# DLRM tower: embedding gathers, pairwise dot products and a three-layer MLP

A Trainium2 kernel in raw Bass, and a series of changes to it. Each change is traced through the code, then its result is given.

Pool gathers embedding rows into an eight-slot ring; for batches 1 and 2 the last four fields come instead from one-hot matmuls against tables held in SBUF. In a loop over 59 of the 60 row pairs PE transposes rows into `xt_ps`, multiplies gram pairs into `gram_ps` and runs the MLP of batches 0 to 2 at steps given by `TURN`; the last pair is transposed in the loop's last step, and the last grams and batch 3's MLP follow the loop. DVE and ACT share the copies out of PSUM: a unit of eight tiles goes into `slots`, where DVE's `take_upper` selects entries, and is then spread into `z`. Each engine has its own instruction stream, and counting semaphores such as `gram_ready`, `blocks_ready`, `slots_ready` and `z_dve` order them. The lists `GRAMS`, `ENDED`, `TURN` and `HOTS`, computed on the host, fix the step at which each engine does each piece.

## The inputs

The reference program's inputs, by name, type and shape:

~~~text
dense_ctx: float32 [512, 16]
ids: int32 [512, 32]
tbl_0: float32 [12500, 256]
tbl_1: float32 [1250, 256]
tbl_2: float32 [12500, 256]
tbl_3: float32 [1000, 256]
tbl_4: float32 [12500, 256]
tbl_5: float32 [1250, 256]
tbl_6: float32 [1250, 256]
tbl_7: float32 [1250, 256]
tbl_8: float32 [1250, 256]
tbl_9: float32 [12500, 256]
tbl_10: float32 [12500, 256]
tbl_11: float32 [1250, 256]
tbl_12: float32 [1000, 256]
tbl_13: float32 [1000, 256]
tbl_14: float32 [1250, 256]
tbl_15: float32 [1250, 256]
tbl_16: float32 [12500, 256]
tbl_17: float32 [12500, 256]
tbl_18: float32 [1250, 256]
tbl_19: float32 [1000, 256]
tbl_20: float32 [12500, 256]
tbl_21: float32 [1250, 256]
tbl_22: float32 [1250, 256]
tbl_23: float32 [1250, 256]
tbl_24: float32 [1000, 256]
tbl_25: float32 [1250, 256]
tbl_26: float32 [1250, 256]
tbl_27: float32 [1250, 256]
tbl_28: float32 [1000, 256]
tbl_29: float32 [1000, 256]
tbl_30: float32 [1000, 256]
tbl_31: float32 [1250, 256]
W_top1: float32 [512, 512]
b_top1: float32 [512]
W_top2: float32 [512, 256]
b_top2: float32 [256]
W_top3: float32 [256, 1]
~~~

## The kernel

This version passes the check below.

~~~python
from contextlib import ExitStack
import concourse.bass as bass
import numpy as np
from concourse import mybir
F32 = mybir.dt.float32
I32 = mybir.dt.int32
ALU = mybir.AluOpType
ACT = mybir.ActivationFunctionType
P = 128
B = 512
F = 32
D = 256
KD = D // P
CTX = 16
H1, H2 = 512, 256
KH1, KH2 = H1 // P, H2 // P
J = P // F
TILES = B // J
UNIT = 8
UNITS = TILES // UNIT
GRAM_PAIRS = TILES // 2
RING = 8
XT_RING = 8
S = F // 2
Q = 4
MM = S // Q
N = 128
WARM = 14
FIRST = 4
BATCHES = 4
BT = TILES // BATCHES
HOT = (1, 2)
LAST = BATCHES - 1
HOT_ROWS = (1000, 1000, 1000, 1250)
HF = len(HOT_ROWS)
HOT_FIELD = F - HF
CHUNKS = [-(-r // P) for r in HOT_ROWS]
CHUNK_AT = [sum(CHUNKS[:f]) for f in range(HF)]
MOST = max(CHUNKS)
def chunk_rows(f, c):
    return min(P, HOT_ROWS[f] - P * c)
A = 4
GATHERS = HOT_FIELD // A
PAIR = [p for b in range(BATCHES)
        for p in ([(b, v, i) for v in range(2) for i in range(GATHERS)] if b in HOT
                  else [(b, t) for t in range(BT // 2)])]
PAIRS = len(PAIR)
LAST_PAIR = PAIRS - 1
PLAIN = [p for p in range(PAIRS) if PAIR[p][0] not in HOT]
def gram_of(p):
    b, t = PAIR[p]
    return BT // 2 * b + t
def pairs_before(q):
    b, t = divmod(q, BT // 2)
    return PAIR.index((b, t // UNIT, GATHERS - 1) if b in HOT else (b, t)) + 1
APART = 2
RELU1, LAYER2, RELU2, LAYER3, KEEP = 4, 5, 6, 7, 8
GRAMS, TURN = [], []
def layer_passes(step):
    return sum({LAYER2: 16, LAYER3: 4}.get(step - t, 10 if 0 <= step - t < 4 else 0) for t in TURN)
for step in range(PAIRS):
    at = sum(map(len, GRAMS))
    due = [q for q in range(at, GRAM_PAIRS) if pairs_before(q) <= step]
    most = 2 if layer_passes(step) < 10 else 1 if layer_passes(step) < 16 else 0
    GRAMS.append(due[:most if len(due) >= UNIT or PAIR[step][0] not in HOT else min(most, 1)])
    TURN += [step + APART for q in GRAMS[step] if q % (BT // 2) == BT // 2 - 1]
ENDED = [[q // 4 for q in GRAMS[step] if q % 4 == 3] for step in range(PAIRS)]
SHARE = 22
HOT_FROM = 6
def passes(step):
    return 4 + 8 * len(GRAMS[step]) + layer_passes(step)
HOT_LIST = [(HF * h + f, k, c) for h in range(len(HOT)) for f in range(HF) for k in range(KD) for c in range(CHUNKS[f])]
HOTS, at = [], 0
for step in range(PAIRS):
    many = max(0, (SHARE - passes(step)) // 2) if step >= HOT_FROM else 0
    HOTS.append(HOT_LIST[at:at + many])
    at += len(HOTS[-1])
HOT_BEGINS = {f: min(s for s in range(PAIRS) if any(x[0] == f for x in HOTS[s])) for f in range(HF * len(HOT))}
HOT_ENDS = {f: max(s for s in range(PAIRS) if any(x[0] == f for x in HOTS[s])) for f in range(HF * len(HOT))}
LAST_UNIT = UNITS - 1
CELLS = [(j, q) for j in range(J) for q in range(Q)]
DVE_CELLS, ACT_CELLS = CELLS[:9], CELLS[9:]
LAST_CELLS = [CELLS[:7], CELLS[7:13], CELLS[13:]]
LANE = np.arange(F)[:, None]
SLOT = np.arange(S)[None, :]
TAKES_UPPER = np.where(LANE < S, LANE >= SLOT, LANE - S < SLOT)
def samples(batch):
    return slice(batch * N, (batch + 1) * N)
def dlrm_tower(nc, table, ids, eye, takes_upper, ctx_t, w1z, w1c, b1, w2, b2, w3, y):
    with ExitStack() as stack:
        def sbuf(name, shape, dt=F32):
            return stack.enter_context(nc.sbuf_tensor(name, shape, dt))
        def psum(name, shape):
            return stack.enter_context(nc.psum_tensor(name, shape, F32))
        def sem(name):
            return stack.enter_context(nc.semaphore(name))
        ids_sb = sbuf("ids_sb", [P, B // J + 1], I32)
        row_number = sbuf("row_number", [P, B // J], I32)
        rows = sbuf("rows", [P, RING, D])
        identity = sbuf("identity", [P, P])
        b1_sb = sbuf("b1_sb", [P, KH1])
        b2_sb = sbuf("b2_sb", [P, KH2])
        w3_sb = sbuf("w3_sb", [P, KH2])
        upper_sb = sbuf("upper_sb", [P, UNIT, S], I32)
        row_number_t = sbuf("row_number_t", [P, len(HOT), F], I32)
        hot_number = sbuf("hot_number", [P, len(HOT), J, GATHERS], I32)
        ids_bc = sbuf("ids_bc", [P, J, HF, B // J + 1], I32)
        table_row = sbuf("table_row", [P, MOST], I32)
        hot_table = sbuf("hot_table", [P, sum(CHUNKS), D])
        one_hot = sbuf("one_hot", [P, 2, MOST, J, F])
        hot_xt = sbuf("hot_xt", [P, len(HOT), J, KD, F, F])
        xt = sbuf("xt", [P, XT_RING, 2, KD, P])
        slots = sbuf("slots", [P, 2, UNIT, F])
        z = sbuf("z", [P, MM, B])
        ctx_sb = sbuf("ctx_sb", [P, B])
        w1c_sb = sbuf("w1c_sb", [P, H1])
        w1z_sb = sbuf("w1z_sb", [P, MM, H1])
        w2_sb = sbuf("w2_sb", [P, KH1, H2])
        h1_sb = sbuf("h1_sb", [P, KH1, N])
        h2_sb = sbuf("h2_sb", [P, KH2, N])
        y_sb = sbuf("y_sb", [1, B])
        xt_ps = [psum(f"xt_ps{i}", [P, 2, KD, P]) for i in range(2)]
        gram_ps = [psum(f"gram_ps{i}", [P, UNIT, J, F]) for i in range(2)]
        mlp_ps = psum("mlp_ps", [P, 4, N])
        hot_ps = psum("hot_ps", [P, 2, J, KD, F])
        ids_loaded = sem("ids_loaded")
        identity_loaded = sem("identity_loaded")
        upper_loaded = sem("upper_loaded")
        ctx_loaded = sem("ctx_loaded")
        ctx_cleared = sem("ctx_cleared")
        w1_loaded = sem("w1_loaded")
        b1_loaded = sem("b1_loaded")
        b2_loaded = sem("b2_loaded")
        w3_loaded = sem("w3_loaded")
        w2_loaded = sem("w2_loaded")
        ids_bc_loaded = sem("ids_bc_loaded")
        hot_loaded = [sem(f"hot_table{f}_loaded") for f in range(HF)]
        table_rows = sem("table_rows")
        one_hot_ready = sem("one_hot_ready")
        hot_done = sem("hot_fields_done")
        hot_copied = sem("hot_field_pairs_copied")
        turned = sem("row_numbers_turned")
        hot_numbered = sem("hot_numbered")
        numbered = sem("numbered")
        rows_landed = [sem(f"rows_landed{i}") for i in range(RING)]
        transposed = sem("pairs_transposed")
        xt_ready = [sem("xt_even_ready"), sem("xt_odd_ready")]
        last_xt_ready = [sem("xt_126_ready"), sem("xt_127_ready")]
        gram_ready = sem("gram_pairs_ready")
        blocks_ready = sem("blocks_ready")
        last_blocks_ready = sem("last_blocks_ready")
        slots_ready = sem("slots_ready")
        z_dve = sem("z_dve")
        z_act = sem("z_act")
        z_pool = sem("z_pool")
        h1_done = sem("h1_done")
        h1_ready = sem("h1_ready")
        h2_done = sem("h2_done")
        h2_ready = sem("h2_ready")
        y_done = sem("y_done")
        y_ready = sem("y_ready")
        y_stored = sem("y_stored")
        def h1_ps(batch, n):
            if batch == LAST and n == 1:
                return xt_ps[1][:, 0, 0, :]
            if batch == LAST and n > 1:
                return gram_ps[0][:, UNIT // 2 * (n - 2)].rearrange("p j f -> p (j f)")
            return mlp_ps[:, n, :]
        def tile_ps(n):
            if n == 2 * PAIRS - 1:
                return hot_ps[:, 0].rearrange("p j k f -> p (j k f)").rearrange("p (k s) -> p k s", k=KD)
            return xt_ps[n // 2 % 2][:, n % 2]
        def product_ps(t):
            if t >= TILES - 2:
                return xt_ps[0][:, 1, t % 2, :]
            return gram_ps[t // UNIT % 2][:, t % UNIT].rearrange("p j f -> p (j f)")
        def h2_ps(batch, n):
            if batch == LAST and n == 1:
                return hot_ps[:, 0].rearrange("p j k f -> p (j k f)")[:, 0:N]
            return mlp_ps[:, 2 + n, :]
        def y_ps(batch):
            return mlp_ps[0:1, 0, :]
        def hot_place(pair):
            h, f = divmod(2 * pair, HF)
            return hot_xt[:, h, :, :, :, HOT_FIELD + f:HOT_FIELD + f + 2].rearrange("p j k s f -> p f (j k) s")
        block = stack.enter_context(nc.Block())
        @block.sync
        def _(sp):
            sp.dma_start(ids_sb[:], ids).then_inc(ids_loaded, 16)
            sp.dma_start(identity[:], eye).then_inc(identity_loaded, 16)
            def load_table(f):
                at = table.shape[0] - sum(HOT_ROWS[f:])
                full = HOT_ROWS[f] // P
                held = hot_table[:, CHUNK_AT[f]:CHUNK_AT[f + 1] if f + 1 < HF else sum(CHUNKS), :]
                sp.dma_start(held[:, 0:full, :], table[at:at + P * full, :].rearrange("(c p) d -> p c d", p=P)
                             ).then_inc(hot_loaded[f], 16)
                sp.dma_start(held[0:chunk_rows(f, full), full, :], table[at + P * full:at + HOT_ROWS[f], :]
                             ).then_inc(hot_loaded[f], 16)
            sp.wait_ge(transposed, 1)
            sp.dma_start(upper_sb[:], takes_upper).then_inc(upper_loaded, 16)
            sp.dma_start(ids_bc[:], ids.rearrange("(j f) t -> j f t", f=F)[None, :, HOT_FIELD:F, :]
                         .broadcast_to(ids_bc.shape)).then_inc(ids_bc_loaded, 16)
            load_table(0)
            sp.wait_ge(transposed, 3)
            load_table(1)
            sp.wait_ge(ctx_cleared, 1)
            sp.dma_start(ctx_sb[0:CTX, :], ctx_t).then_inc(ctx_loaded, 16)
            sp.dma_start(w1c_sb[0:CTX, :], w1c).then_inc(ctx_loaded, 16)
            sp.wait_ge(transposed, 6)
            load_table(2)
            sp.dma_start(w1z_sb[:], w1z).then_inc(w1_loaded, 16)
            sp.wait_ge(transposed, 9)
            load_table(3)
            sp.dma_start(b1_sb[:], b1).then_inc(b1_loaded, 16)
            sp.dma_start(w2_sb[:], w2.rearrange("(k p) n -> p k n", p=P)).then_inc(w2_loaded, 16)
            sp.dma_start(b2_sb[:], b2).then_inc(b2_loaded, 16)
            sp.dma_start(w3_sb[:], w3).then_inc(w3_loaded, 16)
            sp.wait_ge(y_ready, LAST + 1)
            sp.dma_start(y.rearrange("b o -> o b"), y_sb[:]).then_inc(y_stored, 16)
            sp.wait_ge(y_stored, 16)
        def spread(engine, copy, cells, done, u):
            engine.wait_ge(slots_ready, u + 1 if u < LAST_UNIT else u + 2)
            b, v = divmod(u, BT // UNIT)
            for j, q in cells:
                held = slots[F * j:F * j + F, u % 2, :, 0:S].rearrange("p g (m q) -> p m g q", q=Q)
                if b in HOT:
                    to = z[F * q:F * q + F, :, samples(b)].rearrange("p m (g j v) -> p m g j v", j=J, v=J)[:, :, :, j, v]
                else:
                    to = z[F * q:F * q + F].rearrange("p m (g j) -> p m g j", j=J)[:, :, UNIT * u:UNIT * (u + 1), j]
                last = copy(to, held[:, :, :, q])
            last.then_inc(done, 1)
        @block.gpsimd
        def _(pool):
            nc.gpsimd.iota(table_row[:], [[P, MOST]], base=0, channel_multiplier=1).then_inc(table_rows, 1)
            def gather(n, numbers):
                nc.gpsimd.indirect_dma_start(
                    rows[:, n % RING, :], None, table, bass.IndirectOffsetOnAxis(ap=numbers, axis=0),
                ).then_inc(rows_landed[n % RING], 16)
            for p in range(PAIRS):
                if p in (0, FIRST // 2):
                    pool.wait_ge(numbered, 1 if p == 0 else 2)
                if p >= RING // 2:
                    pool.wait_ge(transposed, p - RING // 2 + 1)
                b = PAIR[p][0]
                if b in HOT:
                    pool.wait_ge(hot_numbered, 1)
                for n in range(2):
                    if b in HOT:
                        v, i = PAIR[p][1:]
                        gather(2 * p + n, hot_number[:, HOT.index(b), 2 * v + n, i:i + 1])
                    else:
                        t = BT * b + 2 * PAIR[p][1] + n
                        gather(2 * p + n, row_number[:, t:t + 1])
            pool.wait_ge(transposed, PAIRS + 1)
            spread(pool, nc.gpsimd.tensor_copy, CELLS, z_pool, LAST_UNIT - 1)
            spread(pool, nc.gpsimd.tensor_copy, LAST_CELLS[2], z_pool, LAST_UNIT)
        def copy_pair(engine, copy, p):
            engine.wait_ge(transposed, p + 1)
            if PAIR[p][0] in HOT:
                b, v, i = PAIR[p]
                to = hot_xt[:, HOT.index(b), 2 * v:2 * v + 2, :, :, A * i:A * (i + 1)].rearrange("p j k s a -> p (j k) a s")
                held = xt_ps[p % 2][:].rearrange("p n k (a s) -> p (n k) a s", a=A)
                copy(to, held).then_inc(xt_ready[p % 2], 1)
                return
            place = PLAIN.index(p)
            if place >= XT_RING:
                engine.wait_ge(gram_ready, gram_of(PLAIN[place - XT_RING]) + 1)
            copy(xt[:, place % XT_RING], xt_ps[p % 2][:]).then_inc(xt_ready[p % 2], 1)
        LAST_PLACE = len(PLAIN) - 1
        def copy_last(engine, copy, i):
            engine.wait_ge(gram_ready, gram_of(PLAIN[LAST_PLACE - XT_RING]) + 1)
            engine.wait_ge(transposed, LAST_PAIR + 1 + i)
            copy(xt[:, LAST_PLACE % XT_RING, i], tile_ps(2 * LAST_PAIR + i)).then_inc(last_xt_ready[i], 1)
        def take_blocks(engine, copy, quadrants, u, tiles, pairs, done):
            engine.wait_ge(gram_ready, pairs)
            if u >= 2:
                engine.wait_ge(z_dve, u - 1)
                engine.wait_ge(z_act, u - 1)
            for j in quadrants:
                held = gram_ps[u % 2][F * j:F * j + F, tiles, j, :]
                if pairs == GRAM_PAIRS:
                    held = xt_ps[0][F * j:F * j + F, 1].rearrange("p g (j f) -> p g j f", j=J)[:, :, j, :]
                last = copy(slots[F * j:F * j + F, u % 2, tiles, :], held)
            last.then_inc(done, 1)
        ALL, FIRST_SIX, LAST_TWO = slice(0, UNIT), slice(0, UNIT - 2), slice(UNIT - 2, UNIT)
        @block.vector
        def _(dve):
            def take_upper(u, tiles, taken, times):
                dve.wait_ge(upper_loaded, 16)
                dve.wait_ge(taken, times)
                nc.vector.copy_predicated(slots[:, u % 2, tiles, 0:S], upper_sb[:, tiles, :],
                                          slots[:, u % 2, tiles, S:F]).then_inc(slots_ready, 1)
            def relu2(batch, n):
                dve.wait_ge(b2_loaded, 16)
                dve.wait_ge(h2_done, batch * KH2 + (n + 1 if batch == LAST else KH2))
                nc.vector.tensor_scalar(h2_sb[:, n, 0:N], h2_ps(batch, n), b2_sb[:, n:n + 1], 0.0,
                                        ALU.add, ALU.max).then_inc(h2_ready, 1)
            def keep_y(batch):
                dve.wait_ge(y_done, batch + 1)
                nc.vector.tensor_copy(y_sb[0:1, samples(batch)], y_ps(batch)).then_inc(y_ready, 1)
            def unit(u):
                take_blocks(dve, nc.vector.tensor_copy, (0, 1), u, ALL, UNIT // 2 * (u + 1), blocks_ready)
                take_upper(u, ALL, blocks_ready, 2 * (u + 1))
                if u < LAST_UNIT - 1:
                    spread(dve, nc.vector.tensor_copy, DVE_CELLS, z_dve, u)
            dve.wait_ge(ids_loaded, 16)
            for tiles in (slice(0, FIRST), slice(FIRST, TILES)):
                some = ids_sb[:, tiles]
                nc.vector.tensor_tensor(row_number[:, tiles], some, ids_sb[:, TILES:TILES + 1].broadcast_to(some.shape),
                                        ALU.add).then_inc(numbered, 1)
            nc.vector.memset(ctx_sb[:], 0.0)
            nc.vector.memset(w1c_sb[:], 0.0).then_inc(ctx_cleared, 1)
            dve.wait_ge(numbered, 2)
            for h, b in enumerate(HOT):
                done = nc.vector.transpose(row_number_t[:, h, :], row_number[:, BT * b:BT * (b + 1)])
            done.then_inc(turned, 1)
            dve.wait_ge(turned, 1)
            for a in range(A):
                for j in range(J):
                    done = nc.vector.tensor_copy(hot_number[F * a:F * a + F, :, j, :],
                                                 row_number_t[F * j:F * j + F, :, a:HOT_FIELD:A])
            done.then_inc(hot_numbered, 1)
            def mark(field):
                h, f = divmod(field, HF)
                c = CHUNKS[f]
                if field == 0:
                    dve.wait_ge(ids_bc_loaded, 16)
                    dve.wait_ge(table_rows, 1)
                if field >= 2:
                    dve.wait_ge(hot_done, field - 1)
                to = one_hot[:, field % 2, 0:c]
                number = ids_bc[:, :, f, BT * HOT[h]:BT * (HOT[h] + 1)]
                nc.vector.tensor_tensor(to, number[:, None].broadcast_to(to.shape),
                                        table_row[:, 0:c, None, None].broadcast_to(to.shape),
                                        ALU.is_equal).then_inc(one_hot_ready, 1)
            for p in range(LAST_PAIR):
                if p % 2 == 0:
                    copy_pair(dve, nc.vector.tensor_copy, p)
                for u in ENDED[p]:
                    unit(u)
                for field in HOT_BEGINS:
                    if p == (HOT_ENDS[field - 2] + 1 if field >= 2 else HOT_FROM - 2):
                        mark(field)
                for batch in range(LAST):
                    if p == TURN[batch] + RELU2:
                        for n in range(KH2):
                            relu2(batch, n)
                    if p == TURN[batch] + KEEP:
                        keep_y(batch)
            copy_last(dve, nc.vector.tensor_copy, 1)
            for batch in range(LAST):
                if TURN[batch] + KEEP >= LAST_PAIR:
                    keep_y(batch)
            take_blocks(dve, nc.vector.tensor_copy, (0, 1), LAST_UNIT, FIRST_SIX, GRAM_PAIRS - 1, blocks_ready)
            take_upper(LAST_UNIT, FIRST_SIX, blocks_ready, 2 * UNITS)
            take_blocks(dve, nc.vector.tensor_copy, (0, 1), LAST_UNIT, LAST_TWO, GRAM_PAIRS, last_blocks_ready)
            take_upper(LAST_UNIT, LAST_TWO, last_blocks_ready, 2)
            spread(dve, nc.vector.tensor_copy, LAST_CELLS[0], z_dve, LAST_UNIT)
            for n in range(KH2):
                relu2(LAST, n)
            keep_y(LAST)
        @block.scalar
        def _(act):
            def relu1(batch, n):
                act.wait_ge(b1_loaded, 16)
                act.wait_ge(h1_done, batch * KH1 + (n + 1 if batch == LAST else KH1))
                nc.scalar.activation(h1_sb[:, n, 0:N], h1_ps(batch, n), ACT.Relu,
                                     bias=b1_sb[:, n:n + 1]).then_inc(h1_ready, 1)
            def copy_hot(pair):
                act.wait_ge(hot_done, 2 * (pair + 1))
                nc.scalar.copy(hot_place(pair), hot_ps[:].rearrange("p f j k s -> p f (j k) s")).then_inc(hot_copied, 1)
            for p in range(LAST_PAIR):
                for pair in range(HF * len(HOT) // 2):
                    if p == HOT_ENDS[2 * pair + 1] + 1:
                        copy_hot(pair)
                for u in ENDED[p]:
                    take_blocks(act, nc.scalar.copy, (2, 3), u, ALL, UNIT // 2 * (u + 1), blocks_ready)
                if p % 2 == 1:
                    copy_pair(act, nc.scalar.copy, p)
                for u in ENDED[p - 1] if p else []:
                    if u < LAST_UNIT - 1:
                        spread(act, nc.scalar.copy, ACT_CELLS, z_act, u)
                for batch in range(LAST):
                    if p == TURN[batch] + RELU1:
                        for n in range(KH1):
                            relu1(batch, n)
            copy_last(act, nc.scalar.copy, 0)
            act.wait_ge(slots_ready, LAST_UNIT)
            take_blocks(act, nc.scalar.copy, (2, 3), LAST_UNIT, FIRST_SIX, GRAM_PAIRS - 1, blocks_ready)
            take_blocks(act, nc.scalar.copy, (2, 3), LAST_UNIT, LAST_TWO, GRAM_PAIRS, last_blocks_ready)
            spread(act, nc.scalar.copy, LAST_CELLS[1], z_act, LAST_UNIT)
            for n in range(KH1):
                relu1(LAST, n)
        @block.tensor
        def _(pe):
            def transpose(n):
                pe.wait_ge(rows_landed[n % RING], 16 * (n // RING + 1))
                for k in range(KD):
                    done = nc.tensor.transpose(tile_ps(n)[:, k, :], rows[:, n % RING, k * P:(k + 1) * P], identity[:])
                return done
            def transposes(p):
                if p >= 2:
                    pe.wait_ge(xt_ready[p % 2], p // 2)
                transpose(2 * p)
                transpose(2 * p + 1).then_inc(transposed, 1)
            def last_transposes():
                pe.wait_ge(xt_ready[1], LAST_PAIR // 2)
                transpose(2 * LAST_PAIR).then_inc(transposed, 1)
                pe.wait_ge(hot_copied, HF * len(HOT) // 2)
                transpose(2 * LAST_PAIR + 1).then_inc(transposed, 1)
            def product(t):
                b, rest = divmod(t, BT)
                for k in range(KD):
                    if b in HOT:
                        v, g = divmod(rest, UNIT)
                        x = hot_xt[:, HOT.index(b), v, k, J * g:J * (g + 1), :].rearrange("p s f -> p (s f)")
                    else:
                        x = xt[:, PLAIN.index(PAIR.index((b, rest // 2))) % XT_RING, t % 2, k, :]
                    done = nc.tensor.matmul(product_ps(t), x, x, start=(k == 0), stop=(k == KD - 1))
                return done
            def hot(field, k, c):
                h, f = divmod(field, HF)
                if k == 0 and c == 0:
                    if h == 0:
                        pe.wait_ge(hot_loaded[f], 32)
                    pe.wait_ge(one_hot_ready, field + 1)
                    if field >= 2 and field % 2 == 0:
                        pe.wait_ge(hot_copied, field // 2)
                r = chunk_rows(f, c)
                done = nc.tensor.matmul(hot_ps[:, field % 2, :, k, :], hot_table[0:r, CHUNK_AT[f] + c, k * P:(k + 1) * P],
                                        one_hot[0:r, field % 2, c], start=(c == 0), stop=(c == CHUNKS[f] - 1))
                if k == KD - 1 and c == CHUNKS[f] - 1:
                    done.then_inc(hot_done, 1)
            def gram(q):
                u = q // 4
                last = pairs_before(q) - 1
                if q // (BT // 2) in HOT:
                    if q % UNIT == 0:
                        pe.wait_ge(xt_ready[0], last // 2 + 1)
                        pe.wait_ge(xt_ready[1], (last + 1) // 2)
                        pe.wait_ge(hot_copied, HF // 2 * (HOT.index(q // (BT // 2)) + 1))
                else:
                    pe.wait_ge(xt_ready[last % 2], last // 2 + 1)
                if q % 4 == 0 and u >= 2:
                    pe.wait_ge(blocks_ready, 2 * (u - 1))
                product(2 * q)
                product(2 * q + 1).then_inc(gram_ready, 1)
            def last_gram():
                pe.wait_ge(last_xt_ready[0], 1)
                product(TILES - 2)
                pe.wait_ge(last_xt_ready[1], 1)
                product(TILES - 1).then_inc(gram_ready, 1)
            def context(batch, n):
                pe.wait_ge(ctx_loaded, 32)
                if batch and n == 0:
                    pe.wait_ge(y_ready, batch)
                nc.tensor.matmul(h1_ps(batch, n), w1c_sb[:, n * P:(n + 1) * P], ctx_sb[:, samples(batch)],
                                 start=True, stop=False)
            def z_complete(batch):
                pe.wait_ge(w1_loaded, 16)
                units = BT // UNIT * (batch + 1) - (batch == LAST)
                pe.wait_ge(z_dve, units)
                pe.wait_ge(z_act, units)
                if batch == LAST:
                    pe.wait_ge(z_pool, 2)
            def layer1(batch, n):
                for m in range(MM):
                    done = nc.tensor.matmul(h1_ps(batch, n), w1z_sb[:, m, n * P:(n + 1) * P], z[:, m, samples(batch)],
                                            start=False, stop=(m == MM - 1))
                done.then_inc(h1_done, 1)
            def layer2(batch, n, chunks):
                pe.wait_ge(w2_loaded, 16)
                for k in chunks:
                    pe.wait_ge(h1_ready, batch * KH1 + (k + 1))
                    last = nc.tensor.matmul(h2_ps(batch, n), w2_sb[:, k, n * P:(n + 1) * P],
                                            h1_sb[:, k, 0:N], start=(k == 0), stop=(k == KH1 - 1))
                    if k == KH1 - 1:
                        last.then_inc(h2_done, 1)
            def layer3(batch):
                pe.wait_ge(w3_loaded, 16)
                for k in range(KH2):
                    pe.wait_ge(h2_ready, batch * KH2 + (k + 1 if batch == LAST else KH2))
                    last = nc.tensor.matmul(y_ps(batch), w3_sb[:, k:k + 1], h2_sb[:, k, 0:N], start=(k == 0),
                                            stop=(k == KH2 - 1))
                last.then_inc(y_done, 1)
            pe.wait_ge(identity_loaded, 16)
            for p in range(LAST_PAIR):
                transposes(p)
                if p == LAST_PAIR - 1:
                    last_transposes()
                for q in GRAMS[p]:
                    gram(q)
                for batch in range(LAST):
                    n = p - TURN[batch]
                    if 0 <= n < KH1:
                        if n == 0:
                            z_complete(batch)
                        context(batch, n)
                        layer1(batch, n)
                    if n == LAYER2:
                        pe.wait_ge(h1_ready, batch * KH1 + KH1)
                        for i in range(KH2):
                            layer2(batch, i, range(KH1))
                    if n == LAYER3:
                        layer3(batch)
                for field, k, c in HOTS[p]:
                    hot(field, k, c)
            for q in range(sum(map(len, GRAMS[:LAST_PAIR])), GRAM_PAIRS - 1):
                gram(q)
            last_gram()
            pe.wait_ge(last_xt_ready[0], 1)
            pe.wait_ge(last_xt_ready[1], 1)
            pe.wait_ge(blocks_ready, 2 * LAST_UNIT)
            for n in range(KH1):
                context(LAST, n)
            for _ in range(WARM):
                nc.tensor.transpose(hot_ps[:, 1].rearrange("p j k f -> p (j k f)")[:, 0:N], identity[:], identity[:])
            z_complete(LAST)
            layer1(LAST, 0)
            for k in range(KH1):
                if k + 1 < KH1:
                    layer1(LAST, k + 1)
                for n in range(KH2):
                    layer2(LAST, n, [k])
            layer3(LAST)
def kernel(**inputs):
    import concourse.bacc as bacc
    from concourse.bass_utils import run_bass_kernel_spmd
    tables = [np.asarray(inputs[f"tbl_{f}"]) for f in range(F)]
    first_row = np.concatenate([[0], np.cumsum([t.shape[0] for t in tables])[:-1]]).astype(np.int32)
    w1 = np.asarray(inputs["W_top1"])
    pair_row = np.zeros((F, F), np.int64)
    pair_row[np.triu_indices(F, k=1)] = np.arange(F * (F - 1) // 2)
    w1z = np.zeros((P, MM, H1), w1.dtype)
    for lane in range(F):
        for slot in range(S):
            other = slot + S * int(TAKES_UPPER[lane, slot])
            if lane != other and not (lane >= S and other == lane - S):
                w1z[F * (slot % Q) + lane, slot // Q] = w1[pair_row[min(lane, other), max(lane, other)]]
    arrays = {
        "table": np.concatenate(tables),
        "ids": np.concatenate([np.asarray(inputs["ids"]).reshape(B // J, P).T, np.tile(first_row, J)[:, None]], axis=1),
        "eye": np.eye(P, dtype=np.float32),
        "takes_upper": np.repeat(np.tile(TAKES_UPPER.astype(np.int32), (J, 1))[:, None, :], UNIT, axis=1),
        "ctx_t": np.ascontiguousarray(np.asarray(inputs["dense_ctx"]).T),
        "w1z": w1z,
        "w1c": np.ascontiguousarray(w1[F * (F - 1) // 2:]),
        "b1": np.ascontiguousarray(np.asarray(inputs["b_top1"]).reshape(KH1, P).T),
        "w2": np.asarray(inputs["W_top2"]),
        "b2": np.ascontiguousarray(np.asarray(inputs["b_top2"]).reshape(KH2, P).T),
        "w3": np.ascontiguousarray(np.asarray(inputs["W_top3"]).reshape(KH2, P).T),
    }
    nc = bacc.Bacc("TRN2", target_bir_lowering=False, num_devices=1)
    drams = [nc.dram_tensor(f"in_{name}", a.shape, mybir.dt.from_np(a.dtype), kind="ExternalInput").ap()
             for name, a in arrays.items()]
    y = nc.dram_tensor("out_y", (B, 1), F32, kind="ExternalOutput").ap()
    dlrm_tower(nc, *drams, y)
    result = run_bass_kernel_spmd(nc, [{f"in_{name}": a for name, a in arrays.items()}], core_ids=[0])
    return result.results[0]["out_y"]
~~~

## The check

Each version is built for the chip and then run in the instruction-level simulator with its race detector on. The run must end, and the outputs must be finite and agree with the reference within bounds. A version can fail by a data race (a PSUM bank conflict among them), a semaphore race, a deadlock, NaN or inf, wrong values, a read of memory that it has not written, or a refusal by the build. The simulator fills memory that was never written with NaN and refuses most reads of bytes that still belong to an earlier tile.

## Change 1, to the kernel above

~~~diff
--- before.py
+++ after.py
@@ -53,22 +53,24 @@
 def pairs_before(q):
     b, t = divmod(q, BT // 2)
     return PAIR.index((b, t // UNIT, GATHERS - 1) if b in HOT else (b, t)) + 1
-APART = 2
-RELU1, LAYER2, RELU2, LAYER3, KEEP = 4, 5, 6, 7, 8
-GRAMS, TURN = [], []
-def layer_passes(step):
-    return sum({LAYER2: 16, LAYER3: 4}.get(step - t, 10 if 0 <= step - t < 4 else 0) for t in TURN)
+GRAMS = []
 for step in range(PAIRS):
     at = sum(map(len, GRAMS))
     due = [q for q in range(at, GRAM_PAIRS) if pairs_before(q) <= step]
-    most = 2 if layer_passes(step) < 10 else 1 if layer_passes(step) < 16 else 0
-    GRAMS.append(due[:most if len(due) >= UNIT or PAIR[step][0] not in HOT else min(most, 1)])
-    TURN += [step + APART for q in GRAMS[step] if q % (BT // 2) == BT // 2 - 1]
+    GRAMS.append(due[:2] if len(due) >= UNIT or (len(due) > 1 and PAIR[step][0] not in HOT) else due[:1])
+STEP = {q: step for step in range(PAIRS) for q in GRAMS[step]}
 ENDED = [[q // 4 for q in GRAMS[step] if q % 4 == 3] for step in range(PAIRS)]
+TURN = []
+for b in range(LAST):
+    step = STEP[BT // 2 * b + BT // 2 - 1] + 2
+    while max(map(len, GRAMS[step:step + 4])) > 1:
+        step += 1
+    TURN.append(step)
 SHARE = 22
 HOT_FROM = 6
 def passes(step):
-    return 4 + 8 * len(GRAMS[step]) + layer_passes(step)
+    layers = [{4: 16, 5: 4}.get(step - t, 10 if 0 <= step - t < 4 else 0) for t in TURN]
+    return 4 + 8 * len(GRAMS[step]) + sum(layers)
 HOT_LIST = [(HF * h + f, k, c) for h in range(len(HOT)) for f in range(HF) for k in range(KD) for c in range(CHUNKS[f])]
 HOTS, at = [], 0
 for step in range(PAIRS):
@@ -161,18 +163,18 @@
         y_ready = sem("y_ready")
         y_stored = sem("y_stored")
         def h1_ps(batch, n):
-            if batch == LAST and n == 1:
-                return xt_ps[1][:, 0, 0, :]
-            if batch == LAST and n > 1:
+            if batch == LAST and n < 2:
+                return xt_ps[n][:, 0, 0, :]
+            if batch == LAST:
                 return gram_ps[0][:, UNIT // 2 * (n - 2)].rearrange("p j f -> p (j f)")
-            return mlp_ps[:, n, :]
+            return mlp_ps[:, n % 2, :]
         def tile_ps(n):
             if n == 2 * PAIRS - 1:
                 return hot_ps[:, 0].rearrange("p j k f -> p (j k f)").rearrange("p (k s) -> p k s", k=KD)
             return xt_ps[n // 2 % 2][:, n % 2]
         def product_ps(t):
             if t >= TILES - 2:
-                return xt_ps[0][:, 1, t % 2, :]
+                return mlp_ps[:, t % 2, :]
             return gram_ps[t // UNIT % 2][:, t % UNIT].rearrange("p j f -> p (j f)")
         def h2_ps(batch, n):
             if batch == LAST and n == 1:
@@ -279,7 +281,7 @@
             for j in quadrants:
                 held = gram_ps[u % 2][F * j:F * j + F, tiles, j, :]
                 if pairs == GRAM_PAIRS:
-                    held = xt_ps[0][F * j:F * j + F, 1].rearrange("p g (j f) -> p g j f", j=J)[:, :, j, :]
+                    held = mlp_ps[F * j:F * j + F, 0:2, :].rearrange("p g (j f) -> p g j f", j=J)[:, :, j, :]
                 last = copy(slots[F * j:F * j + F, u % 2, tiles, :], held)
             last.then_inc(done, 1)
         ALL, FIRST_SIX, LAST_TWO = slice(0, UNIT), slice(0, UNIT - 2), slice(UNIT - 2, UNIT)
@@ -342,15 +344,12 @@
                     if p == (HOT_ENDS[field - 2] + 1 if field >= 2 else HOT_FROM - 2):
                         mark(field)
                 for batch in range(LAST):
-                    if p == TURN[batch] + RELU2:
+                    if p == TURN[batch] + KH1:
                         for n in range(KH2):
                             relu2(batch, n)
-                    if p == TURN[batch] + KEEP:
+                    if p == TURN[batch] + KH1 + 1:
                         keep_y(batch)
             copy_last(dve, nc.vector.tensor_copy, 1)
-            for batch in range(LAST):
-                if TURN[batch] + KEEP >= LAST_PAIR:
-                    keep_y(batch)
             take_blocks(dve, nc.vector.tensor_copy, (0, 1), LAST_UNIT, FIRST_SIX, GRAM_PAIRS - 1, blocks_ready)
             take_upper(LAST_UNIT, FIRST_SIX, blocks_ready, 2 * UNITS)
             take_blocks(dve, nc.vector.tensor_copy, (0, 1), LAST_UNIT, LAST_TWO, GRAM_PAIRS, last_blocks_ready)
@@ -363,7 +362,7 @@
         def _(act):
             def relu1(batch, n):
                 act.wait_ge(b1_loaded, 16)
-                act.wait_ge(h1_done, batch * KH1 + (n + 1 if batch == LAST else KH1))
+                act.wait_ge(h1_done, batch * KH1 + (n + 1))
                 nc.scalar.activation(h1_sb[:, n, 0:N], h1_ps(batch, n), ACT.Relu,
                                      bias=b1_sb[:, n:n + 1]).then_inc(h1_ready, 1)
             def copy_hot(pair):
@@ -381,11 +380,9 @@
                     if u < LAST_UNIT - 1:
                         spread(act, nc.scalar.copy, ACT_CELLS, z_act, u)
                 for batch in range(LAST):
-                    if p == TURN[batch] + RELU1:
-                        for n in range(KH1):
-                            relu1(batch, n)
+                    if TURN[batch] <= p < TURN[batch] + KH1:
+                        relu1(batch, p - TURN[batch])
             copy_last(act, nc.scalar.copy, 0)
-            act.wait_ge(slots_ready, LAST_UNIT)
             take_blocks(act, nc.scalar.copy, (2, 3), LAST_UNIT, FIRST_SIX, GRAM_PAIRS - 1, blocks_ready)
             take_blocks(act, nc.scalar.copy, (2, 3), LAST_UNIT, LAST_TWO, GRAM_PAIRS, last_blocks_ready)
             spread(act, nc.scalar.copy, LAST_CELLS[1], z_act, LAST_UNIT)
@@ -446,6 +443,7 @@
                 product(2 * q)
                 product(2 * q + 1).then_inc(gram_ready, 1)
             def last_gram():
+                pe.wait_ge(y_ready, LAST)
                 pe.wait_ge(last_xt_ready[0], 1)
                 product(TILES - 2)
                 pe.wait_ge(last_xt_ready[1], 1)
@@ -495,18 +493,19 @@
                     if 0 <= n < KH1:
                         if n == 0:
                             z_complete(batch)
+                        if n:
+                            pe.wait_ge(h1_ready, batch * KH1 + n)
                         context(batch, n)
                         layer1(batch, n)
-                    if n == LAYER2:
+                    if n == KH1:
                         pe.wait_ge(h1_ready, batch * KH1 + KH1)
                         for i in range(KH2):
                             layer2(batch, i, range(KH1))
-                    if n == LAYER3:
+                    if n == KH1 + 1:
                         layer3(batch)
                 for field, k, c in HOTS[p]:
                     hot(field, k, c)
-            for q in range(sum(map(len, GRAMS[:LAST_PAIR])), GRAM_PAIRS - 1):
-                gram(q)
+            gram(GRAM_PAIRS - 2)
             last_gram()
             pe.wait_ge(last_xt_ready[0], 1)
             pe.wait_ge(last_xt_ready[1], 1)
~~~

The change fixes the gram schedule before the MLP steps, gives layer 1 two alternating parts of `mlp_ps`, moves the last two products there, and drops ACT's wait on `slots_ready`. Two things are to be checked: whether `blocks_ready` reaches `take_upper`'s count for each unit only after both engines' copies of that unit, and whether each part of `mlp_ps` is read before it is overwritten.

Each unit adds two to `blocks_ready`, one from DVE and one from ACT, and `take_upper` of unit u waits for 2(u + 1). ACT's `spread` of u waits for `slots_ready` at u + 1, and units end at least two steps apart (45, 47, 49), so up to unit 13 ACT spreads u before it copies u + 1. Unit 14, spread by Pool, ends at step 56. `gram(GRAM_PAIRS - 2)` needs `xt_ready[0]` at 30, from DVE's `copy_pair` of pair 58, which DVE issues after passing its wait for 30. ACT's copy of unit 15 needs `gram_ready` at 63, so it follows that wait.

Layer 1 writes part n % 2 of `mlp_ps`, and before n = 1, 2, 3 PE waits for `h1_ready` at batch * KH1 + n, so every earlier chunk has been read. Layer 2 waits for all four chunks. Layer 3's result in part 0 is kept before the next `context`, by `y_ready`. `TURN` is 18, 38, 51, so every early `keep_y` is in the loop, and `last_gram` waits for `y_ready` at 3 before it takes parts 0 and 1. Batch 3's layer 3 reuses part 0 only after `z_complete(LAST)`, behind the copies of both products.

Verdict: it passes the check.

Result: the version passed the check.

## Change 2, on top of change 1

~~~diff
--- before.py
+++ after.py
@@ -114,8 +114,8 @@
         xt = sbuf("xt", [P, XT_RING, 2, KD, P])
         slots = sbuf("slots", [P, 2, UNIT, F])
         z = sbuf("z", [P, MM, B])
-        ctx_sb = sbuf("ctx_sb", [P, B])
-        w1c_sb = sbuf("w1c_sb", [P, H1])
+        ctx_sb = sbuf("ctx_sb", [CTX, B])
+        w1c_sb = sbuf("w1c_sb", [CTX, H1])
         w1z_sb = sbuf("w1z_sb", [P, MM, H1])
         w2_sb = sbuf("w2_sb", [P, KH1, H2])
         h1_sb = sbuf("h1_sb", [P, KH1, N])
@@ -129,7 +129,6 @@
         identity_loaded = sem("identity_loaded")
         upper_loaded = sem("upper_loaded")
         ctx_loaded = sem("ctx_loaded")
-        ctx_cleared = sem("ctx_cleared")
         w1_loaded = sem("w1_loaded")
         b1_loaded = sem("b1_loaded")
         b2_loaded = sem("b2_loaded")
@@ -169,9 +168,7 @@
                 return gram_ps[0][:, UNIT // 2 * (n - 2)].rearrange("p j f -> p (j f)")
             return mlp_ps[:, n % 2, :]
         def tile_ps(n):
-            if n == 2 * PAIRS - 1:
-                return hot_ps[:, 0].rearrange("p j k f -> p (j k f)").rearrange("p (k s) -> p k s", k=KD)
-            return xt_ps[n // 2 % 2][:, n % 2]
+            return xt_ps[0][:, 0] if n == 2 * PAIRS - 1 else xt_ps[n // 2 % 2][:, n % 2]
         def product_ps(t):
             if t >= TILES - 2:
                 return mlp_ps[:, t % 2, :]
@@ -205,9 +202,8 @@
             load_table(0)
             sp.wait_ge(transposed, 3)
             load_table(1)
-            sp.wait_ge(ctx_cleared, 1)
-            sp.dma_start(ctx_sb[0:CTX, :], ctx_t).then_inc(ctx_loaded, 16)
-            sp.dma_start(w1c_sb[0:CTX, :], w1c).then_inc(ctx_loaded, 16)
+            sp.dma_start(ctx_sb[:], ctx_t).then_inc(ctx_loaded, 16)
+            sp.dma_start(w1c_sb[:], w1c).then_inc(ctx_loaded, 16)
             sp.wait_ge(transposed, 6)
             load_table(2)
             sp.dma_start(w1z_sb[:], w1z).then_inc(w1_loaded, 16)
@@ -253,8 +249,6 @@
                     else:
                         t = BT * b + 2 * PAIR[p][1] + n
                         gather(2 * p + n, row_number[:, t:t + 1])
-            pool.wait_ge(transposed, PAIRS + 1)
-            spread(pool, nc.gpsimd.tensor_copy, CELLS, z_pool, LAST_UNIT - 1)
             spread(pool, nc.gpsimd.tensor_copy, LAST_CELLS[2], z_pool, LAST_UNIT)
         def copy_pair(engine, copy, p):
             engine.wait_ge(transposed, p + 1)
@@ -303,15 +297,12 @@
             def unit(u):
                 take_blocks(dve, nc.vector.tensor_copy, (0, 1), u, ALL, UNIT // 2 * (u + 1), blocks_ready)
                 take_upper(u, ALL, blocks_ready, 2 * (u + 1))
-                if u < LAST_UNIT - 1:
-                    spread(dve, nc.vector.tensor_copy, DVE_CELLS, z_dve, u)
+                spread(dve, nc.vector.tensor_copy, DVE_CELLS, z_dve, u)
             dve.wait_ge(ids_loaded, 16)
             for tiles in (slice(0, FIRST), slice(FIRST, TILES)):
                 some = ids_sb[:, tiles]
                 nc.vector.tensor_tensor(row_number[:, tiles], some, ids_sb[:, TILES:TILES + 1].broadcast_to(some.shape),
                                         ALU.add).then_inc(numbered, 1)
-            nc.vector.memset(ctx_sb[:], 0.0)
-            nc.vector.memset(w1c_sb[:], 0.0).then_inc(ctx_cleared, 1)
             dve.wait_ge(numbered, 2)
             for h, b in enumerate(HOT):
                 done = nc.vector.transpose(row_number_t[:, h, :], row_number[:, BT * b:BT * (b + 1)])
@@ -349,7 +340,7 @@
                             relu2(batch, n)
                     if p == TURN[batch] + KH1 + 1:
                         keep_y(batch)
-            copy_last(dve, nc.vector.tensor_copy, 1)
+            copy_last(dve, nc.vector.tensor_copy, 0)
             take_blocks(dve, nc.vector.tensor_copy, (0, 1), LAST_UNIT, FIRST_SIX, GRAM_PAIRS - 1, blocks_ready)
             take_upper(LAST_UNIT, FIRST_SIX, blocks_ready, 2 * UNITS)
             take_blocks(dve, nc.vector.tensor_copy, (0, 1), LAST_UNIT, LAST_TWO, GRAM_PAIRS, last_blocks_ready)
@@ -377,13 +368,12 @@
                 if p % 2 == 1:
                     copy_pair(act, nc.scalar.copy, p)
                 for u in ENDED[p - 1] if p else []:
-                    if u < LAST_UNIT - 1:
-                        spread(act, nc.scalar.copy, ACT_CELLS, z_act, u)
+                    spread(act, nc.scalar.copy, ACT_CELLS, z_act, u)
                 for batch in range(LAST):
                     if TURN[batch] <= p < TURN[batch] + KH1:
                         relu1(batch, p - TURN[batch])
-            copy_last(act, nc.scalar.copy, 0)
             take_blocks(act, nc.scalar.copy, (2, 3), LAST_UNIT, FIRST_SIX, GRAM_PAIRS - 1, blocks_ready)
+            copy_last(act, nc.scalar.copy, 1)
             take_blocks(act, nc.scalar.copy, (2, 3), LAST_UNIT, LAST_TWO, GRAM_PAIRS, last_blocks_ready)
             spread(act, nc.scalar.copy, LAST_CELLS[1], z_act, LAST_UNIT)
             for n in range(KH1):
@@ -403,7 +393,7 @@
             def last_transposes():
                 pe.wait_ge(xt_ready[1], LAST_PAIR // 2)
                 transpose(2 * LAST_PAIR).then_inc(transposed, 1)
-                pe.wait_ge(hot_copied, HF * len(HOT) // 2)
+                pe.wait_ge(xt_ready[0], LAST_PAIR // 2 + 1)
                 transpose(2 * LAST_PAIR + 1).then_inc(transposed, 1)
             def product(t):
                 b, rest = divmod(t, BT)
@@ -456,11 +446,10 @@
                                  start=True, stop=False)
             def z_complete(batch):
                 pe.wait_ge(w1_loaded, 16)
-                units = BT // UNIT * (batch + 1) - (batch == LAST)
-                pe.wait_ge(z_dve, units)
-                pe.wait_ge(z_act, units)
+                pe.wait_ge(z_dve, BT // UNIT * (batch + 1))
+                pe.wait_ge(z_act, BT // UNIT * (batch + 1))
                 if batch == LAST:
-                    pe.wait_ge(z_pool, 2)
+                    pe.wait_ge(z_pool, 1)
             def layer1(batch, n):
                 for m in range(MM):
                     done = nc.tensor.matmul(h1_ps(batch, n), w1z_sb[:, m, n * P:(n + 1) * P], z[:, m, samples(batch)],
@@ -484,8 +473,6 @@
             pe.wait_ge(identity_loaded, 16)
             for p in range(LAST_PAIR):
                 transposes(p)
-                if p == LAST_PAIR - 1:
-                    last_transposes()
                 for q in GRAMS[p]:
                     gram(q)
                 for batch in range(LAST):
@@ -506,6 +493,7 @@
                 for field, k, c in HOTS[p]:
                     hot(field, k, c)
             gram(GRAM_PAIRS - 2)
+            last_transposes()
             last_gram()
             pe.wait_ge(last_xt_ready[0], 1)
             pe.wait_ge(last_xt_ready[1], 1)
~~~

The change shrinks the context buffers to `CTX` partitions, puts the last transpose in `xt_ps[0]`, moves `last_transposes` after the loop, and returns unit `LAST_UNIT - 1`'s spread to DVE and ACT. Two things are to be checked: whether `xt_ps[0][:, 0]` is copied out before each overwrite, and whether the counts of `z_dve`, `z_act` and `z_pool` in `z_complete` cover every cell of `z`.

Even pairs are transposed into `xt_ps[0]`, and `transposes(p)` waits for `xt_ready[0]` at p // 2, one count per even pair already copied. `transpose(2 * LAST_PAIR + 1)` now writes `xt_ps[0][:, 0]` after a wait for 30, which is pair 58's copy. ACT's `copy_last(..., 1)` reads it once `transposed` is 61 and sets `last_xt_ready[1]`, for which PE waits before `context(LAST, 0)` overwrites it. ACT's preceding `take_blocks` needs `gram_ready` at 63, from `gram(62)`, which PE issues before `last_transposes`, so no circle forms.

Units 0 to 14 are spread as 9 cells by DVE and 7 by ACT. Unit 14 ends at step 56, so DVE spreads it there and ACT at step 57. Unit 15 is split 7, 6 and 3, the last for Pool. `z_dve` and `z_act` reach 16 and `z_pool` reaches 1, the counts in `z_complete(LAST)`. Pool's spread waits for `slots_ready` at 17, behind transposes that waited for every gather. The loads fill all 16 partitions of the context buffers, and `context` contracts only those.

Verdict: it passes the check.

Result: the version passed the check.

## Change 3, to the kernel above

~~~diff
--- before.py
+++ after.py
@@ -60,12 +60,12 @@
     return sum({LAYER2: 16, LAYER3: 4}.get(step - t, 10 if 0 <= step - t < 4 else 0) for t in TURN)
 for step in range(PAIRS):
     at = sum(map(len, GRAMS))
-    due = [q for q in range(at, GRAM_PAIRS) if pairs_before(q) <= step]
+    due = [q for q in range(at, GRAM_PAIRS) if pairs_before(q) + (step < PAIRS - 8) <= step]
     most = 2 if layer_passes(step) < 10 else 1 if layer_passes(step) < 16 else 0
     GRAMS.append(due[:most if len(due) >= UNIT or PAIR[step][0] not in HOT else min(most, 1)])
     TURN += [step + APART for q in GRAMS[step] if q % (BT // 2) == BT // 2 - 1]
 ENDED = [[q // 4 for q in GRAMS[step] if q % 4 == 3] for step in range(PAIRS)]
-SHARE = 22
+SHARE = 24
 HOT_FROM = 6
 def passes(step):
     return 4 + 8 * len(GRAMS[step]) + layer_passes(step)
@@ -73,7 +73,10 @@
 HOTS, at = [], 0
 for step in range(PAIRS):
     many = max(0, (SHARE - passes(step)) // 2) if step >= HOT_FROM else 0
-    HOTS.append(HOT_LIST[at:at + many])
+    if at and HOTS[-1] and HOT_LIST[at:] and HOT_LIST[at - 1][0] != HOT_LIST[at][0] and HOT_LIST[at][0] % 2 == 0:
+        many = 0
+    now = HOT_LIST[at:at + many]
+    HOTS.append([x for x in now if x[0] // 2 == now[0][0] // 2])
     at += len(HOTS[-1])
 HOT_BEGINS = {f: min(s for s in range(PAIRS) if any(x[0] == f for x in HOTS[s])) for f in range(HF * len(HOT))}
 HOT_ENDS = {f: max(s for s in range(PAIRS) if any(x[0] == f for x in HOTS[s])) for f in range(HF * len(HOT))}
~~~

The change delays most gram pairs by a step, raises `SHARE`, and keeps each step's hot matmuls within one pair of fields, with a gap between pairs. Two things are to be checked: whether PE issues all the matmuls behind each `hot_copied` count before the `gram` or `hot` that waits for it, and whether `GRAMS` and `TURN` still place every unit and layer where the engines' loops reach them.

Fields 0 and 1 hold 32 hot matmuls, fields 2 and 3 hold 36, and fields 4 to 7 repeat this. With six per step from step 6, the first pair of fields ends at step 11, step 12 is the gap, and the second pair runs from step 13 to 18. The third runs from 20 to 26 and the fourth from 28 to 34. ACT's `copy_hot` stands at steps 12, 19, 27 and 35. `hot` of fields 2, 4 and 6, at steps 13, 20 and 28, waits for 1, 2 and 3 copies. `gram(16)` is at step 25 and needs 2; `gram(32)` is at step 38 and needs 4. Every matmul behind a count is earlier in PE's stream.

Gram pairs 15, 31 and 47 fall at steps 17, 38 and 49, so `TURN` is 19, 40, 51. For batch 2, `RELU2` is at 57 and `LAYER3` at 58, inside `range(LAST_PAIR)`; `KEEP` at 59 is handled after the loop. Pair 59 is at step 58, so unit 14 is taken in the loop. The loop after it issues pairs 60, 61 and 62.

Verdict: it passes the check.

Result: the version passed the check.

## Change 4, on top of change 3

~~~diff
--- before.py
+++ after.py
@@ -53,7 +53,7 @@
 def pairs_before(q):
     b, t = divmod(q, BT // 2)
     return PAIR.index((b, t // UNIT, GATHERS - 1) if b in HOT else (b, t)) + 1
-APART = 2
+APART = 3
 RELU1, LAYER2, RELU2, LAYER3, KEEP = 4, 5, 6, 7, 8
 GRAMS, TURN = [], []
 def layer_passes(step):
~~~

The change raises `APART` from 2 to 3, so each batch's MLP steps start one step later after its last gram pair. Two things are to be checked: whether the fields behind each `hot_copied` count are multiplied before the `gram` that waits for it, and whether `RELU2` and `LAYER3` of every batch before `LAST` fall at steps inside `range(LAST_PAIR)`.

With `APART` at 3 the hot matmuls of the four pairs of fields end at steps 11, 18, 27 and 35, and ACT's `copy_hot` stands one step after each. `gram(16)` is at step 24 and needs `hot_copied` at 2; `gram(32)` is at step 38 and needs 4. The first place holds.

Gram pair 47 falls at step 50, so `TURN[2]` is 53. `RELU2` is then step 59 and `LAYER3` step 60, but the engines' loops end at 58. PE never issues `layer3(2)`, and `y_done` stays at 2. `KEEP` at 61 sends DVE to `keep_y(2)` after its loop, where it waits for 3 for ever.

The later MLP steps also push gram pair 59 to step 59. Unit 14 is then in `ENDED[59]`, which neither DVE nor ACT visits. `blocks_ready` stays at 28 and `slots_ready` at 14. PE issues pairs 59 to 63 after its loop and stops at `pe.wait_ge(blocks_ready, 2 * LAST_UNIT)`, which is 30. ACT and Pool stop for `slots_ready` at 15, and SP waits for `y_ready` at 4. No engine is left to add to any of these counts.

Verdict: it deadlocks.

Result: the version deadlocked.

~~~text
DeadlockException: Deadlock detected!
simulate(): machine quiescent with 18 timeline(s) still parked — deadlock:
  core 0 I-1264: parked on SemWait { wait: SyncWait { sync_type: semaphore, id: 138, ant_name: Some("slots_ready"), wait_mode: sem_ge_imm, wait_value: Some(15), wait_reg: None }, receive_overhead_ns: 4 }
  core 0 I-2334: parked on SemWait { wait: SyncWait { sync_type: semaphore, id: 136, ant_name: Some("blocks_ready"), wait_mode: sem_ge_imm, wait_value: Some(30), wait_reg: None }, receive_overhead_ns: 12 }
  core 0 I-530: parked on SemWait { wait: SyncWait { sync_type: semaphore, id: 138, ant_name: Some("slots_ready"), wait_mode: sem_ge_imm, wait_value: Some(15), wait_reg: None }, receive_overhead_ns: 35 }
[cut]
~~~

## Change 5, on top of change 3

~~~diff
--- before.py
+++ after.py
@@ -508,7 +508,7 @@
                         layer3(batch)
                 for field, k, c in HOTS[p]:
                     hot(field, k, c)
-            for q in range(sum(map(len, GRAMS[:LAST_PAIR])), GRAM_PAIRS - 1):
+            for q in range(sum(map(len, GRAMS)), GRAM_PAIRS - 1):
                 gram(q)
             last_gram()
             pe.wait_ge(last_xt_ready[0], 1)
~~~

The change starts PE's loop over the remaining gram pairs after all those listed in `GRAMS`, instead of after those listed before `LAST_PAIR`. Two things are to be checked: whether every pair listed in `GRAMS[LAST_PAIR]` is issued so that `gram_ready` reaches the counts waited for, and whether PE still waits on `blocks_ready` before `LAST_UNIT`'s products reuse `gram_ps`.

At step 58 `GRAMS` holds pairs 58 and 59, and `GRAMS[LAST_PAIR]`, step 59, holds 60 and 61. PE's loop runs over `range(LAST_PAIR)`, so it issues pairs 0 to 59 and never visits step 59. `sum(map(len, GRAMS))` is 62, so the loop after it issues only pair 62, and `last_gram` adds one more. `gram_ready` ends at 60 + 1 + 1 = 62.

DVE and ACT take `LAST_UNIT`'s first six tiles with `pairs` equal to `GRAM_PAIRS - 1`, which is 63, and both stop there. `slots_ready` stays at 15, so Pool's last spread, which needs 17, stops too. `z_dve` stays at 14 and PE stops in `z_complete(LAST)`, which needs 15. `keep_y(LAST)` is behind DVE's stop, so SP never sees `y_ready` at 4. PE has no increment of `gram_ready` left to issue.

The wait on `blocks_ready` for unit 15 sits in pair 60, the one with q % 4 == 0, and is lost with it. Tiles 0 to 3 of `gram_ps[1]` also keep unit 13's products, but no copy passes the count of 63 to read them.

Verdict: it deadlocks.

Result: the version deadlocked.

~~~text
DeadlockException: Deadlock detected!
simulate(): machine quiescent with 8 timeline(s) still parked — deadlock:
  Core 0: ACT is stuck at I-1284 (EventSemaphore, just before kernel.py:286): gram_pairs_ready (Sem135) is 62 and must be >= 63. Everything found on this core that adds to it has run; PE I-2342 (Matmult, kernel.py:422) is the last in program order.
  Core 0: DVE is stuck at I-950 (EventSemaphore, just before kernel.py:286): gram_pairs_ready (Sem135) is 62 and must be >= 63. Everything found on this core that adds to it has run; PE I-2342 (Matmult, kernel.py:422) is the last in program order.
[cut]
~~~

## Change 6, to the kernel above

~~~diff
--- before.py
+++ after.py
@@ -53,22 +53,22 @@
 def pairs_before(q):
     b, t = divmod(q, BT // 2)
     return PAIR.index((b, t // UNIT, GATHERS - 1) if b in HOT else (b, t)) + 1
-APART = 2
-RELU1, LAYER2, RELU2, LAYER3, KEEP = 4, 5, 6, 7, 8
-GRAMS, TURN = [], []
-def layer_passes(step):
-    return sum({LAYER2: 16, LAYER3: 4}.get(step - t, 10 if 0 <= step - t < 4 else 0) for t in TURN)
+GRAMS = []
 for step in range(PAIRS):
     at = sum(map(len, GRAMS))
     due = [q for q in range(at, GRAM_PAIRS) if pairs_before(q) <= step]
-    most = 2 if layer_passes(step) < 10 else 1 if layer_passes(step) < 16 else 0
-    GRAMS.append(due[:most if len(due) >= UNIT or PAIR[step][0] not in HOT else min(most, 1)])
-    TURN += [step + APART for q in GRAMS[step] if q % (BT // 2) == BT // 2 - 1]
+    GRAMS.append(due[:2] if len(due) >= UNIT or (len(due) > 1 and PAIR[step][0] not in HOT) else due[:1])
+STEP = {q: step for step in range(PAIRS) for q in GRAMS[step]}
 ENDED = [[q // 4 for q in GRAMS[step] if q % 4 == 3] for step in range(PAIRS)]
+APART = 3
+RELU1, RELU2 = 4, 6
+TURN = [STEP[BT // 2 * (b + 1) - 1] + APART for b in range(LAST)]
+LAYER2, LAYER3, KEEP = RELU1 + 2, RELU2 + 2, RELU2 + 3
 SHARE = 22
 HOT_FROM = 6
 def passes(step):
-    return 4 + 8 * len(GRAMS[step]) + layer_passes(step)
+    layers = [{LAYER2: 16, LAYER3: 4}.get(step - t, 10 if 0 <= step - t < 4 else 0) for t in TURN]
+    return 4 + 8 * len(GRAMS[step]) + sum(layers)
 HOT_LIST = [(HF * h + f, k, c) for h in range(len(HOT)) for f in range(HF) for k in range(KD) for c in range(CHUNKS[f])]
 HOTS, at = [], 0
 for step in range(PAIRS):
@@ -342,7 +342,7 @@
                     if p == (HOT_ENDS[field - 2] + 1 if field >= 2 else HOT_FROM - 2):
                         mark(field)
                 for batch in range(LAST):
-                    if p == TURN[batch] + RELU2:
+                    if p == TURN[batch] + LAYER2 + 1:
                         for n in range(KH2):
                             relu2(batch, n)
                     if p == TURN[batch] + KEEP:
@@ -385,7 +385,6 @@
                         for n in range(KH1):
                             relu1(batch, n)
             copy_last(act, nc.scalar.copy, 0)
-            act.wait_ge(slots_ready, LAST_UNIT)
             take_blocks(act, nc.scalar.copy, (2, 3), LAST_UNIT, FIRST_SIX, GRAM_PAIRS - 1, blocks_ready)
             take_blocks(act, nc.scalar.copy, (2, 3), LAST_UNIT, LAST_TWO, GRAM_PAIRS, last_blocks_ready)
             spread(act, nc.scalar.copy, LAST_CELLS[1], z_act, LAST_UNIT)
@@ -505,8 +504,7 @@
                         layer3(batch)
                 for field, k, c in HOTS[p]:
                     hot(field, k, c)
-            for q in range(sum(map(len, GRAMS[:LAST_PAIR])), GRAM_PAIRS - 1):
-                gram(q)
+            gram(GRAM_PAIRS - 2)
             last_gram()
             pe.wait_ge(last_xt_ready[0], 1)
             pe.wait_ge(last_xt_ready[1], 1)
~~~

The change builds `GRAMS` without regard to the MLP, places the MLP steps from `STEP`, issues one gram pair after the loop, and drops ACT's wait on `slots_ready`. Two things are to be checked: whether `blocks_ready` reaches `take_upper`'s count for each unit only after both engines' copies, and whether every gram pair and every step of batches before `LAST` is issued.

`take_upper` of unit u waits for `blocks_ready` at 2(u + 1), two counts per unit. Through unit 13, ACT's `spread` waits for `slots_ready` at u + 1 one step after the unit ends, and the next unit ends two or more steps later, so ACT copies u + 1 after DVE's wait for u. Unit 14 has no ACT spread. Its last gram pair, 59, is at step 56, so DVE passes its wait for 30 before it issues `copy_pair` of pair 58. That copy brings `xt_ready[0]` to 30, which `gram(62)` needs, and `gram(62)` brings `gram_ready` to 63, which ACT's copy of unit 15 needs. The order holds without the dropped wait.

Steps up to 58 issue gram pairs 0 to 61, `GRAMS[59]` is pair 62 alone, `gram(GRAM_PAIRS - 2)` issues it, and `last_gram` issues 63. `STEP` gives 16, 36 and 47, so `TURN` is 19, 39, 50. For batch 2, ReLU 1 is at step 54, layer 2 at 56, ReLU 2 at 57 and layer 3 at 58, all in the loops. `KEEP` is at 59, and DVE's loop after `copy_last` calls it.

Verdict: it passes the check.

Result: the version passed the check.

## Change 7, on top of change 6

~~~diff
--- before.py
+++ after.py
@@ -348,9 +348,6 @@
                     if p == TURN[batch] + KEEP:
                         keep_y(batch)
             copy_last(dve, nc.vector.tensor_copy, 1)
-            for batch in range(LAST):
-                if TURN[batch] + KEEP >= LAST_PAIR:
-                    keep_y(batch)
             take_blocks(dve, nc.vector.tensor_copy, (0, 1), LAST_UNIT, FIRST_SIX, GRAM_PAIRS - 1, blocks_ready)
             take_upper(LAST_UNIT, FIRST_SIX, blocks_ready, 2 * UNITS)
             take_blocks(dve, nc.vector.tensor_copy, (0, 1), LAST_UNIT, LAST_TWO, GRAM_PAIRS, last_blocks_ready)
~~~

The change removes the DVE loop after `copy_last` that calls `keep_y` for batches whose `KEEP` step is at or past `LAST_PAIR`. Two things are to be checked: whether `TURN[batch] + KEEP` falls inside `range(LAST_PAIR)` for every batch before `LAST`, and whether `y_ready` reaches the counts that `context` and the final store wait for.

In the version it starts from, `TURN` is 19, 39, 50 and `KEEP` is `RELU2 + 3`, which is 9. The keep steps are 28, 48 and 59. `range(LAST_PAIR)` ends at 58, so the loop keeps batches 0 and 1 only. The removed lines were the only other call of `keep_y` for a batch before `LAST`, so nothing issues `keep_y(2)`.

PE issues `layer3(2)` at step 58, so `y_done` reaches 3, but `y_ready` stays at 2. After `last_gram`, `context(LAST, 0)` waits for `y_ready` at `batch`, which is 3, because its output is part 0 of `mlp_ps`, where batch 2's result lies. PE stops before any layer 1 of batch 3.

ACT finishes its spread and stops in `relu1(LAST, 0)` for `h1_done` at 13, with 12 given. DVE's only remaining increment of `y_ready` is `keep_y(LAST)`, behind `relu2(LAST, 0)`, which waits for `h2_done` at 7. That comes from PE's layer 2, behind the stopped `context`. PE needs DVE and DVE needs PE, so the circle is closed, and SP's wait for `y_ready` at 4 never passes.

Verdict: it deadlocks.

Result: the version deadlocked.

~~~text
DeadlockException: Deadlock detected!
simulate(): machine quiescent with 42 timeline(s) still parked — deadlock:
  core 0 I-1298: parked on SemWait { wait: SyncWait { sync_type: semaphore, id: 142, ant_name: Some("h1_done"), wait_mode: sem_ge_imm, wait_value: Some(13), wait_reg: None }, receive_overhead_ns: 8 }
  core 0 I-1300: parked on DeviceAcquire { device: Engine { engine: Activation, component: WAIT_STAGE }, role: OTHER, parts: DeviceParts { mask: 65535, mode: 0 } }
  core 0 I-2356: parked on DeviceAcquire { device: Engine { engine: PE, component: WAIT_STAGE }, role: OTHER, parts: DeviceParts { mask: 65535, mode: 0 } }
  core 0 I-2356: parked on SemWait { wait: SyncWait { sync_type: semaphore, id: 147, ant_name: Some("y_ready"), wait_mode: sem_ge_imm, wait_value: Some(3), wait_reg: None }, receive_overhead_ns: 29 }
[cut]
~~~
